# A change to a kernel

A Trainium2 kernel in Tile for eight cores. Each change is traced through the code before it is run; then its result is given, and at the end why.

## The inputs

From the reference program:

~~~python
kernel_name = 'mk_adaln_d1_jaxref_r8_fc2da2'
_drawn_inputs = setup_float32
def setup_float32(seed: int=0):
    np.random.seed(seed)
    _w = jnp.asarray
    def _L0_attn_setup():
        import math
        import jax, jax.numpy as jnp
        import numpy as np
        N_HEADS = 16
        LOCAL_HEADS = 8
        GLOBAL_HEADS = N_HEADS - LOCAL_HEADS
        WINDOW = 32
        NEG_INF = -1e+30
        key = jax.random.key(0)
        ks = jax.random.split(key, 6)
        B, S, E = (1, 512, 128)
        inp = {'hidden_states': jax.random.normal(ks[0], (B, S, E), dtype=jnp.float32), 'Wq': jax.random.normal(ks[1], (E, E), dtype=jnp.float32) * (1.0 / math.sqrt(E)), 'Wk': jax.random.normal(ks[2], (E, E), dtype=jnp.float32) * (1.0 / math.sqrt(E)), 'Wv': jax.random.normal(ks[3], (E, E), dtype=jnp.float32) * (1.0 / math.sqrt(E)), 'Wo': jax.random.normal(ks[4], (E, E), dtype=jnp.float32) * (1.0 / math.sqrt(E)), 'bo': jnp.zeros((E,), dtype=jnp.float32)}
        return inp
    _L0_attn_in = _L0_attn_setup()
    def _L0_ffn_setup():
        import jax, jax.numpy as jnp
        import numpy as np
        E = 16
        H = 128
        F = 256
        TOP_K = 1
        B, S = (2, 128)
        key = jax.random.key(0)
        ks = jax.random.split(key, 7)
        s = 0.02
        return {'hidden_states': jax.random.normal(ks[0], (B, S, H), jnp.float32), 'w_router': jax.random.normal(ks[1], (E, H), jnp.float32) * s, 'gate_up_proj': jax.random.normal(ks[2], (E, H, 2 * F), jnp.float32) * s, 'down_proj': jax.random.normal(ks[3], (E, F, H), jnp.float32) * s, 'w_gate': jax.random.normal(ks[4], (F, H), jnp.float32) * s, 'w_up': jax.random.normal(ks[5], (F, H), jnp.float32) * s, 'w_down': jax.random.normal(ks[6], (H, F), jnp.float32) * s}
    _L0_ffn_in = _L0_ffn_setup()
    _L0_c = _w((lambda *s: np.random.randn(*s).astype(np.float32) * 0.05)(4, 128))
    _L0_wmod = _w((lambda *s: np.random.randn(*s).astype(np.float32) * 0.05)(128, 6 * 128) * 128 ** (-0.5))
    _d = {'L0_attn_hidden_states': _L0_attn_in['hidden_states'], 'L0_attn_Wq': _L0_attn_in['Wq'], 'L0_attn_Wk': _L0_attn_in['Wk'], 'L0_attn_Wv': _L0_attn_in['Wv'], 'L0_attn_Wo': _L0_attn_in['Wo'], 'L0_attn_bo': _L0_attn_in['bo'], 'L0_ffn_w_router': _L0_ffn_in['w_router'], 'L0_ffn_gate_up_proj': _L0_ffn_in['gate_up_proj'], 'L0_ffn_down_proj': _L0_ffn_in['down_proj'], 'L0_ffn_w_gate': _L0_ffn_in['w_gate'], 'L0_ffn_w_up': _L0_ffn_in['w_up'], 'L0_ffn_w_down': _L0_ffn_in['w_down'], 'L0_c': _L0_c, 'L0_wmod': _L0_wmod}
    _x0 = _d['L0_attn_hidden_states']
    _d['L0_attn_hidden_states'] = jax.random.normal(jax.random.fold_in(jax.random.key(0), 1), (4, 1024, 128), dtype=_x0.dtype)
    del _x0
    return _d
def setup_float32(seed=0):
    import zlib
    import numpy as np
    out = dict(_drawn_inputs(seed))
    spreads = {'L0_attn_bo': (0.0, 0.324)}
    factors = {'L0_ffn_w_router': 8.0,
     'L0_ffn_gate_up_proj': 8.0,
     'L0_ffn_down_proj': 8.0,
     'L0_ffn_w_gate': 8.0,
     'L0_ffn_w_up': 8.0,
     'L0_ffn_w_down': 8.0}
    for name, (base, spread) in spreads.items():
        noise = np.random.default_rng([zlib.crc32(name.encode()), seed]).standard_normal(out[name].shape)
        drawn = base * np.exp(spread * noise) if base else spread * noise
        out[name] = jnp.asarray(drawn.astype(out[name].dtype))
    for name, factor in factors.items():
        out[name] = (out[name] * factor).astype(out[name].dtype)
    return out
def setup_inputs():
    return {k: jnp.asarray(v).astype(jnp.bfloat16) for k, v in setup_float32(0).items()}
~~~

## The kernel

This version passes the check below.

~~~python
import numpy as np
import ml_dtypes
import concourse.bass as bass
import concourse.tile as tile
from concourse import mybir
ACT = mybir.ActivationFunctionType
OP = mybir.AluOpType
AX = mybir.AxisListType
ET = mybir.EngineType
F32 = mybir.dt.float32
F16 = mybir.dt.float16
BF = mybir.dt.bfloat16
NEXP = 16
CAP = 48
RSQ8 = 1.0 / np.sqrt(8.0)
def input_shard_spec():
    ab = ("core_a", "core_b")
    return {
        "L0_attn_hidden_states": (ab, None, None),
        "L0_c": (ab, None),
    }
def _band_masks():
    m = np.zeros((2, 128, 496), np.float32)
    kk = (2 * (np.arange(128) % 64) + np.arange(128) // 64)[:, None]
    n = np.arange(80)[None]
    for c in range(2):
        t = 4 * (n // 2) + 2 * c + n % 2
        diag = (kk <= t)[:, :64]
        band = (kk <= t) & (kk >= t - 32)
        m[c, :, 0:192] = np.tile(diag, (1, 3))
        m[c, :, 192:272] = band
        m[c, :, 272:400] = np.tile(band[:, :64], (1, 2))
        m[c, :, 400:432] = np.tile(band[:, 64:80], (1, 2))
    return m.astype(ml_dtypes.bfloat16)
def _consts():
    p = np.arange(128)
    bf = np.zeros((128, 416), np.float32)
    bf[:, 0:128] = np.eye(128)
    bf[:, 128:256] = p[:, None] < p[None, :]
    bf[:, 256:384] = 1.0
    bf[:, 384:400] = 64.0 * (15 - np.arange(16))[None]
    bf[:, 400:416] = (p[:, None] // 8) == np.arange(16)[None]
    col = np.zeros((128, 18), np.float32)
    for j in range(4):
        col[:, j] = ((p % 32) // 8 == j) * RSQ8
    col[:, 4:12] = p[:, None] + 128.0 * np.arange(8)[None]
    col[:, 13] = 1.0
    col[:, 16] = 1.0
    hf = np.zeros((128, 128 + NEXP * CAP), np.float16)
    hf[:, 0:128] = np.eye(128)
    hf[:, 128:] = (64 * np.arange(NEXP)[:, None] + np.arange(CAP)[None]).reshape(1, -1)
    return bf.astype(ml_dtypes.bfloat16), col, hf
def kernel(tc, ins, outs):
    nc = tc.nc
    x = ins["L0_attn_hidden_states"]
    out = outs[0]
    V, S, G, T = nc.vector, nc.scalar, nc.gpsimd, nc.tensor
    cbf_np, col_np, chf_np = _consts()
    masks_d = nc.inline_tensor(_band_masks(), name="bandmasks")
    cbf_d = nc.inline_tensor(cbf_np, name="cbf")
    chf_d = nc.inline_tensor(chf_np, name="chf")
    colc_d = nc.inline_tensor(col_np, name="colc")
    with (
        tc.sbuf_pool(name="w", bufs=1) as W,
        tc.sbuf_pool(name="pt", bufs=8) as PTP,
        tc.sbuf_pool(name="pp", bufs=3) as PP,
        tc.psum_pool(name="ps2", bufs=2) as PS2,
        tc.psum_pool(name="pso", bufs=2) as PSO,
        tc.psum_pool(name="ps1", bufs=2) as PS1,
        tc.manual_schedule(engines={ET.PE, ET.Activation, ET.DVE, ET.Pool, ET.SP}),
    ):
        def sb(shape, dt, name):
            return W.tile(shape, dt, name=name)
        def two(shape, dt, name):
            return PS2.tile(shape, dt, name=name, tag="two")
        def one(shape, dt, name):
            return PS1.tile(shape, dt, name=name, tag="one")
        def obank(shape, dt, name):
            return PSO.tile(shape, dt, name=name, tag="o")
        xa = [sb([128, 4, 128], BF, f"xa{g}") for g in range(2)]
        wqkvo = sb([128, 4, 128], BF, "wqkvo")
        cT = sb([128, 1], BF, "cT")
        wmod = sb([128, 6, 128], BF, "wmod")
        chf = sb([128, 128 + NEXP * CAP], F16, "chf")
        cbf = sb([128, 416], BF, "cbf")
        colc_t = sb([128, 18], F32, "colc")
        mask = sb([128, 496], BF, "mask")
        xq = sb([128, 2, 2, 128], BF, "xq")
        boT = sb([128, 1], BF, "boT")
        wr = sb([16, 128], BF, "wr")
        wgu = sb([128, 4, 128], BF, "wgu")
        wd = sb([128, 256], BF, "wd")
        egu = sb([128, NEXP, 512], BF, "egu")
        edn = sb([128, NEXP, 2, 128], BF, "edn")
        wz = sb([128, 512], BF, "wz")
        V.memset(wz[:], 0.0)
        S.dma_start(out=cT[:], in_=ins["L0_c"].rearrange("o e -> e o"))
        for g in range(2):
            nc.sync.dma_start(
                out=xa[g][:].rearrange("p (b w) e -> p b (w e)", b=2),
                in_=x[0, 512 * g : 512 * g + 512, :].rearrange("(b p w) e -> p b (w e)", b=2, w=2),
            )
            if g == 0:
                S.dma_start(out=wmod[:], in_=ins["L0_wmod"].rearrange("k (j e) -> k j e", j=6))
                G.dma_start(out=chf[:, 0:128], in_=chf_d[:, 0:128])
                G.dma_start(out=cbf[:], in_=cbf_d[:, :])
        for n, k in ((1, "Wk"), (0, "Wq"), (2, "Wv")):
            nc.sync.dma_start(out=wqkvo[:, n, :], in_=ins["L0_attn_" + k][:, :])
        S.preload_act_table(ACT.Exp)
        G.dma_start(out=colc_t[:], in_=colc_d[:, :])
        par = nc.sync.snap(nc.sync.partition_id() % 2)
        nc.sync.dma_start(out=mask[:], in_=masks_d[bass.ds(par, 1), :, :])
        nc.sync.dma_start(
            out=xq[:].rearrange("p s w e -> p s (w e)"),
            in_=x[0].rearrange("(s i c w) e -> i s c (w e)", i=128, c=2, w=2)[:, :, bass.ds(par, 1), :],
        )
        G.dma_start(out=wqkvo[:, 3, :], in_=ins["L0_attn_Wo"][:, :])
        G.dma_start(out=boT[:], in_=ins["L0_attn_bo"].rearrange("(e o) -> e o", o=1))
        G.dma_start(out=wr[:], in_=ins["L0_ffn_w_router"][:, :])
        ident = cbf[:, 0:128]
        tri = cbf[:, 128:256]
        ones = cbf[:, 256:384]
        e64 = cbf[0:1, 384:400]
        idh = chf[:, 0:128]
        iota = chf[:, 128:]
        addv = colc_t[:, 12:18]
        va = [sb([128, 4, 16, 32], BF, f"va{g}") for g in range(2)]
        mhalf = sb([128, 4], F32, "mhalf")
        onesh = sb([1, 256], F16, "onesh")
        onesq = sb([128, 128], F16, "onesq")
        onesm = sb([128, 128], F32, "onesm")
        G.memset(mhalf[:], -0.5)
        V.memset(va[0][:], 0.0)
        V.memset(va[0][:, :, :, 8:9], 1.0)
        par_v = V.snap(V.partition_id() % 2)
        y = [sb([128, 8, 128], BF, f"y{h}") for h in range(2)]
        nt = [sb([128, 8, 4, 8], F16, f"nt{h}") for h in range(2)]
        th = sb([128, 1], F32, "th")
        sc16 = sb([128, 1], F16, "sc16")
        md = sb([128, 6], F32, "md")
        sg = sb([128, 2], F32, "sg")
        mg = sb([128, 2], F32, "mg")
        mdv = md[:].rearrange("p (a b) -> p a b", a=2)
        sa, ca1, ga = md[:, 0:1], md[:, 1:2], md[:, 2:3]
        sbm, cb1, gb = md[:, 3:4], md[:, 4:5], md[:, 5:6]
        xh = [sb([128, 4, 128], F16, f"xh{g}") for g in range(2)]
        st = sb([128, 8, 6], F32, "st")
        mv = sb([128, 8, 2], F32, "mv")
        rs = [sb([128, 4], F32, f"rs{g}") for g in range(2)]
        hT = [sb([128, 512], F16, f"hT{g}") for g in range(2)]
        wT = sb([128, 3, 128], F16, "wT")
        kT = [sb([128, 512], F16, f"kT{g}") for g in range(2)]
        qo = [sb([128, 256], F16, f"qo{g}") for g in range(2)]
        qm = [sb([128, 4, 256], F16, f"qm{g}") for g in range(2)]
        S.activation(th[:], cT[:], ACT.Tanh, scale=0.5)
        def spin(dst, n):
            for _ in range(n):
                T.matmul(dst, wz[:, 0:128], wz[:], start=True, stop=True, skip_group_check=True)
        warm = obank([128, 512], F32, "warm")
        spin(warm[:], 9)
        def stats(g):
            for j in range(4):
                V.bn_stats(st[:, 4 * g + j, :], xa[g][:, j, :])
            for j in range(4):
                V.bn_aggr(mv[:, 4 * g + j, :], st[:, 4 * g + j, :])
            V.tensor_scalar(rs[g][:], mv[:, 4 * g : 4 * g + 4, 1], 1e-5, None, OP.add)
            G.tensor_tensor(rs[g][:], rs[g][:], mhalf[:], OP.pow)
        def xhat(eng, g, j):
            eng.tensor_scalar(xh[g][:, j, :], xa[g][:, j, :], mv[:, 4 * g + j, 0:1], rs[g][:, j : j + 1], OP.subtract, OP.mult)
        stats(0)
        stats(1)
        V.scalar_tensor_tensor(sc16[:], th[:], 1.0, cT[:], OP.add, OP.mult)
        pw = one([128, 3, 128], BF, "pw")
        pm = one([128, 6], F32, "pm")
        for n in (1, 0):
            T.transpose(pw[:, n, :], wqkvo[:, n, :], ident)
        for j in range(6):
            T.matmul(pm[:, j : j + 1], wmod[:, j, :], sc16[:], start=True, stop=True)
        T.transpose(pw[:, 2, :], wqkvo[:, 2, :], ident)
        spin(warm[:], 3)
        V.scalar_tensor_tensor(md[:], pm[:], 0.5, addv, OP.mult, OP.add)
        nmr = sb([128, 1], F32, "nmr")
        V.scalar_tensor_tensor(nmr[:], mv[:, 3, 0:1], -1.0, rs[0][:, 3:4], OP.mult, OP.mult)
        for j in range(3):
            xhat(V, 0, j)
        for n in (1, 0):
            S.copy(
                wT[:, n, :].rearrange("p (r t x) -> p t r x", r=4, t=2),
                pw[:, n, :].rearrange("p (t r x) -> p t r x", t=2, r=4),
            )
        S.copy(wT[:, 2, :], pw[:, 2, :])
        S.activation(xh[0][:, 3, :], xa[0][:, 3, :], ACT.Identity, scale=rs[0][:, 3:4], bias=nmr[:])
        def own(pq):
            return pq.rearrange("p (b h w i c) -> p b h i w c", b=2, h=2, w=2, c=2)
        def qown(g, pq):
            for b in range(2):
                V.tensor_copy(
                    qo[g][:, 128 * b : 128 * b + 128].rearrange("p (h i w) -> p h i w", h=2, w=2),
                    own(pq)[:, b, :, :, :, bass.ds(par_v, 1)].rearrange("p h i w c -> p h i (w c)"),
                )
        def qmask(eng, g, j):
            eng.tensor_scalar(qm[g][:, j, :], qo[g][:], colc_t[:, j : j + 1], None, OP.mult)
        def vaug(g, pv):
            V.tensor_copy(va[g][:, :, :, 0:8], pv[:].rearrange("p j (h d) -> p j h d", d=8))
        def key(t, j):
            return t[:, 128 * (j % 4) : 128 * (j % 4) + 128]
        def tok(t):
            return t.rearrange("p (h w i) -> p w h i", h=2, w=2)
        def px_(t):
            return t.rearrange("p w (h i) -> p w h i", h=2)
        def vmm(g, pv):
            for j in range(4):
                T.matmul(pv[:, j, :], key(hT[g][:], j), wT[:, 2, :], start=True, stop=True)
        pxs = [one([128, 2, 128], F16, "px") for b in range(2)]
        for b in range(2):
            for w in range(2):
                T.transpose(pxs[b][:, w, :], xh[0][:, 2 * b + w, :], idh)
        for b in range(2):
            V.tensor_scalar(tok(hT[0][:, 256 * b : 256 * b + 256]), px_(pxs[b][:]), ca1, sa, OP.mult, OP.add)
        spin(warm[:], 1)
        pk0, pq0 = one([128, 512], F32, "pk0"), one([128, 512], F32, "pq0")
        for p, n in ((pq0, 0), (pk0, 1)):
            for b in range(2):
                T.matmul(p[:, 256 * b : 256 * b + 256], wT[:, n, :], hT[0][:, 256 * b : 256 * b + 256], start=True, stop=True)
        xhat(V, 1, 0)
        xhat(V, 1, 1)
        qown(0, pq0[:])
        S.copy(kT[0][:], pk0[:])
        for j in (2, 3):
            qmask(V, 0, j)
        xhat(V, 1, 2)
        xhat(V, 1, 3)
        pv0 = obank([128, 4, 128], F32, "pv0")
        vmm(0, pv0)
        spin(warm[:], 2)
        nc.sync.dma_start(out=wgu[:, 0:2, :], in_=ins["L0_ffn_w_gate"].rearrange("(a p) h -> p a h", p=128))
        nc.sync.dma_start(out=wgu[:, 2:4, :], in_=ins["L0_ffn_w_up"].rearrange("(a p) h -> p a h", p=128))
        nc.sync.dma_start(out=wd[:], in_=ins["L0_ffn_w_down"][:, :])
        nc.sync.dma_start(out=chf[:, 128:], in_=chf_d[:, 128:])
        for q in range(4):
            nc.sync.dma_start(
                out=egu[:, 4 * q : 4 * q + 4, :],
                in_=ins["L0_ffn_gate_up_proj"][4 * q : 4 * q + 4].rearrange("e h f -> h e f"),
            )
            if q % 2:
                r = q // 2
                nc.sync.dma_start(
                    out=edn[:, 8 * r : 8 * r + 8],
                    in_=ins["L0_ffn_down_proj"][8 * r : 8 * r + 8].rearrange("e (a p) h -> p e a h", p=128),
                )
        G.memset(onesh[:], 1.0)
        G.memset(onesq[:], 1.0)
        G.memset(onesm[:], 1.0 / 128.0)
        G.memset(va[1][:], 0.0)
        G.memset(va[1][:, :, :, 8:9], 1.0)
        for h in range(2):
            G.memset(y[h][:], 0.0)
        def chunks(h):
            j0 = 4 * h
            dg3 = []
            c = 192
            for k, j in enumerate((j0, j0 + 1, j0 + 3)):
                q0 = 64 * (j - j0)
                dg3.append((j, q0, 64, 64 * k))
                if q0 + 64 < 256:
                    dg3.append((j, q0 + 64, 192 - q0, c))
                    c += 192 - q0
            dg1 = [(u, j0 + 2, 128, 64, 64 * u) for u in range(2)] + [(u, j0 + 2, 192, 64, 128 + 64 * u) for u in range(2)]
            glob = {u: ("g3", 512, [(u,) + t for t in dg3]) for u in range(2)}
            loc0 = [(u, j0 + k, 64 * k, 80, 240 * u + 80 * k) for u in range(2) for k in range(3)]
            loc1 = [(u, j0 + 3, 192, 64, 64 * u) for u in range(2)]
            if h:
                loc1 += [(u, 3, 0, 16, 128 + 16 * u) for u in range(2)]
            l0, l1 = ("l0", 480, loc0), ("l1", 160 if h else 128, loc1)
            gm = ("g1", 256, dg1)
            if h == 0:
                return [l0, l1, glob[0], gm, glob[1]]
            full = {(u, k): ("gf", 512, [(u, 2 * k, 0, 256, 0), (u, 2 * k + 1, 0, 256, 256)]) for u in range(2) for k in range(2)}
            return [full[0, 0], full[0, 1], l0, l1, glob[0], gm, glob[1], full[1, 0], full[1, 1]]
        def scores(h, ch, rp, nspin=0):
            kind, width, items = ch
            ps = two([128, 2, 512], F32, "ps")
            loc = kind[0] == "l"
            spin(ps[:, 0, :], nspin)
            for u, j, q0, n, c0 in items:
                for rr in range(2):
                    r = 2 * rp + rr
                    rows = slice(32 * r, 32 * r + 32)
                    T.matmul(
                        ps[:, rr, c0 : c0 + n],
                        key(kT[j // 4][rows, :], j),
                        qm[h][rows, (2 if loc else 0) + u, q0 : q0 + n],
                        start=True,
                        stop=True,
                        tile_position=(32 * r, 0),
                        skip_group_check=True,
                    )
            return ps
        def expmask(h, ch, ps):
            kind, width, items = ch
            pt = PTP.tile([128, 2, 512], BF, name="pt", tag="pt")
            S.activation(pt[:, :, :width], ps[:, :, :width], ACT.Exp)
            return pt
        def domask(h, ch, pt):
            kind, width, items = ch
            eng = G if h and kind[0] == "g" else V
            if kind == "g3":
                eng.tensor_mul(pt[:, :, 0:192], pt[:, :, 0:192], mask[:, 0:192].unsqueeze(1).to_broadcast([128, 2, 192]))
            elif kind == "g1":
                eng.tensor_mul(pt[:, :, 0:128], pt[:, :, 0:128], mask[:, 0:128].unsqueeze(1).to_broadcast([128, 2, 128]))
            elif kind == "l0":
                for rr in range(2):
                    pv_ = pt[:, rr, :480].rearrange("p (m n) -> p m n", m=6)
                    eng.tensor_mul(pv_, pv_, mask[:, 192:272].unsqueeze(1).to_broadcast([128, 6, 80]))
            elif kind == "l1":
                mk = mask[:, 272 : 272 + width]
                eng.tensor_mul(pt[:, :, :width], pt[:, :, :width], mk.unsqueeze(1).to_broadcast([128, 2, width]))
        O = {}
        started = set()
        def pvmm(h, ch, pts):
            kind, width, items = ch
            t = 1 if kind[0] == "l" else 0
            if (h, t) not in O:
                O[h, t] = obank([128, 2, 256], F32, "po")
            po = O[h, t]
            for u, j, q0, n, c0 in items:
                for r in range(4):
                    T.matmul(
                        po[32 * r : 32 * r + 32, u, q0 : q0 + n],
                        va[j // 4][:, j % 4, 8 * t + 2 * r + u, :],
                        pts[r // 2][:, r % 2, c0 : c0 + n],
                        start=(h, t, r) not in started,
                        stop=False,
                        tile_position=(0, 32 * r),
                        skip_group_check=True,
                    )
                    started.add((h, t, r))
        def norm(h, t, us=(0, 1)):
            for k in ([us] if len(us) == 2 else [us]):
                u0, nu = k[0], len(k)
                xt = PP.tile([128, 2, 8, 32], F32, name="xt", tag="xt")
                V.transpose(xt[:, u0 : u0 + nu].rearrange("p u b x -> p (u b x)"), O[h, t][:, u0 : u0 + nu, :].rearrange("p u n -> p (u n)"))
                rl = PP.tile([128, 2, 8], F32, name="rl", tag="rl")
                V.reciprocal(rl[:, u0 : u0 + nu], xt[:, u0 : u0 + nu, :, 8])
                dst = nt[h][:, :, 2 * t + u0 : 2 * t + u0 + nu, :].rearrange("p b u d -> p u b d")
                V.tensor_mul(dst, xt[:, u0 : u0 + nu, :, 0:8], rl[:, u0 : u0 + nu].unsqueeze(3).to_broadcast([128, nu, 8, 8]))
        woh = sb([128, 128], F16, "woh")
        woT = sb([128, 128], F16, "woT")
        bogf = sb([128, 1], F32, "bogf")
        brow = sb([1, 128], F16, "brow")
        wrT = sb([128, 16], F32, "wrT")
        wrp = sb([128, 16], F32, "wrp")
        wrc = sb([128, 16], F32, "wrc")
        cB = sb([128, 16], F32, "cB")
        wds = sb([128, 256], BF, "wds")
        wgT = sb([128, 6, 128], BF, "wgT")
        dg = sb([128, 3, 128], F16, "dg")
        cbB = sb([128, 2, 128], F32, "cbB")
        gbB = sb([128, 128], BF, "gbB")
        eds = sb([128, NEXP, 2, 128], BF, "eds")
        bog = sb([128, 1], F16, "bog")
        def gates():
            V.tensor_scalar(sg[:], mdv[:, :, 2], 0.0, 2.0, OP.is_ge, OP.mult)
            V.tensor_scalar(sg[:], sg[:], -1.0, None, OP.add)
            V.tensor_mul(mg[:], sg[:], mdv[:, :, 2])
            V.tensor_scalar(mg[:], mg[:], 0.25, None, OP.max)
            V.tensor_mul(mdv[:, :, 2], sg[:], mg[:])
        def prep_a():
            G.tensor_scalar(
                woh[:].rearrange("p (r t x) -> p t r x", r=4, t=2),
                wqkvo[:, 3, :].rearrange("p (t r x) -> p t r x", t=2, r=4),
                ga,
                None,
                OP.mult,
            )
            G.tensor_tensor(bog[:], boT[:], ga, OP.mult)
            G.tensor_scalar(wds[:], wd[:], gb, 0.5, OP.mult, OP.mult)
            for k, v in enumerate((cb1, sbm, gb)):
                G.tensor_scalar(dg[:, k, :], idh, v, 0.5 if k == 2 else 1.0, OP.mult, OP.mult)
        def prep_b():
            pz = one([128, 512], F32, "pz")
            pzh = pz[:].bitcast(F16)
            pzb = pz[:].bitcast(BF)
            T.transpose(pzh[:, 0:128], woh[:], idh)
            T.transpose(pzb[:, 256:272], wr[:], ident[0:16, 0:16])
            T.matmul(pz[0:1, 256:384], bog[:], idh, start=True, stop=True)
            V.tensor_copy(woT[:], pzh[:, 0:128])
            V.tensor_copy(wrT[:], pzb[:, 256:272])
            V.tensor_copy(brow[:], pz[0:1, 256:384])
            V.tensor_scalar(wrp[:], wrT[:], cb1, None, OP.mult)
        def prep_c():
            pz = one([128, 2, 16], F32, "pz")
            T.matmul(pz[:, 0, :], onesm[:], wrp[:], start=True, stop=True)
            T.matmul(pz[:, 1, :], sbm.to_broadcast([128, 128]), wrT[:], start=True, stop=True)
            V.tensor_sub(wrc[:], wrp[:], pz[:, 0, :])
            V.tensor_copy(cB[:], pz[:, 1, :])
        def prep_d():
            pz = one([128, 6, 128], BF, "pz")
            for n in range(4):
                T.transpose(pz[:, n, :], wgu[:, n, :], ident)
            for n in range(2):
                T.transpose(pz[:, 4 + n, :], wds[:, 128 * n : 128 * n + 128], ident)
            V.tensor_copy(wgT[:], pz[:])
        def prep_e():
            pz = one([128, 3, 128], F32, "pz")
            T.matmul(pz[:], onesq[:], dg[:], start=True, stop=True)
            V.tensor_copy(cbB[:], pz[:, 0:2, :])
            V.tensor_copy(gbB[:], pz[:, 2, :])
        def edscale(k):
            G.tensor_tensor(
                eds[:, 2 * k : 2 * k + 2].rearrange("p e a h -> p (e a) h"),
                edn[:, 2 * k : 2 * k + 2].rearrange("p e a h -> p (e a) h"),
                gbB[:].unsqueeze(1).to_broadcast([128, 4, 128]),
                OP.mult,
            )
        mine = [sb([128, 2, 128], BF, f"mine{h}") for h in range(2)]
        def post(h):
            tail = h == 1
            attnT = sb([128, 256], F16, f"attnT{h}")
            V.transpose(attnT[:], nt[h][:].rearrange("p b s d -> p (b s d)"))
            aw = attnT[:].rearrange("p (i w) -> p w i", w=2)
            yield
            def residual(px1, first):
                for w in range(2):
                    T.matmul(px1[:, w, :], ident, xq[:, h, w, :], start=(first and w == 0), stop=False, skip_group_check=True)
                for w in range(2):
                    T.matmul(px1[:, w, :], onesh[:, 0:128], brow[:], start=False, stop=False, skip_group_check=True)
                for w in range(2):
                    T.matmul(px1[:, w, :], aw[:, w, :], woT[:], start=False, stop=False, skip_group_check=True)
            pxx = one([128, 4, 128], F32, "pxx")
            for w in range(2):
                T.matmul(pxx[:, w, :], xq[:, h, w, :], ident, start=(w == 0), stop=False, skip_group_check=True)
            T.matmul(pxx[:, 0:2, :], brow[:], onesh[:], start=False, stop=False, skip_group_check=True)
            T.matmul(pxx[:, 0:2, :], woT[:], aw, start=False, stop=False, skip_group_check=True)
            px1 = pxx[:, 2:4, :]
            residual(px1, False)
            x1T = sb([128, 2, 128], F32, f"x1T{h}")
            S.copy(x1T[:], pxx[:, 0:2, :])
            st2 = sb([128, 2, 6], F32, f"st2{h}")
            mv2 = sb([128, 2, 2], F32, f"mv2{h}")
            for w in range(2):
                V.bn_stats(st2[:, w, :], px1[:, w, :])
            for w in range(2):
                V.bn_aggr(mv2[:, w, :], st2[:, w, :])
            rs2 = sb([128, 2], F32, f"rs2{h}")
            V.tensor_scalar(rs2[:], mv2[:, :, 1], 1e-5, None, OP.add)
            G.tensor_tensor(rs2[:], rs2[:], mhalf[:, 0:2], OP.pow)
            xc = sb([128, 2, 128], F32, f"xc{h}")
            for w in range(2):
                V.scalar_tensor_tensor(xc[:, w, :], px1[:, w, :], mv2[:, w, 0:1], cbB[:, 0, :], OP.subtract, OP.mult)
            yield
            misc = one([128, 512], F32, "misc")
            pl = misc[:, 0:32].rearrange("p (w e) -> p w e", w=2)
            pp = misc[:, 32:64].rearrange("p (w e) -> p w e", w=2)
            for w in range(2):
                T.matmul(pl[:, w, :], x1T[:, w, :], wrc[:], start=(w == 0), stop=True, skip_group_check=True)
            T.matmul(pp[:], ones[0:1, :], e64.unsqueeze(1).to_broadcast([1, 2, 16]), start=False, stop=False, skip_group_check=True)
            lg = sb([128, 2, 16], F32, f"lg{h}")
            for w in range(2):
                V.scalar_tensor_tensor(lg[:, w, :], pl[:, w, :], rs2[:, w : w + 1], cB[:], OP.mult, OP.add)
            mx = sb([128, 2], F32, f"mx{h}")
            V.reduce_max(mx[:], lg[:], axis=AX.X)
            oh = sb([128, 2, 16], BF, f"oh{h}")
            V.tensor_tensor(oh[:], lg[:], mx[:].unsqueeze(2).to_broadcast([128, 2, 16]), OP.is_ge)
            sc2 = sb([128, 2], F32, f"sc2{h}")
            S.activation(sc2[:], mx[:], ACT.Tanh, scale=0.5)
            h2t = sb([128, 2, 128], F16, f"h2t{h}")
            for w in range(2):
                V.scalar_tensor_tensor(h2t[:, w, :], xc[:, w, :], rs2[:, w : w + 1], cbB[:, 1, :], OP.mult, OP.add)
            yield
            T.matmul(pp[:], tri, oh[:], start=False, stop=False, skip_group_check=True)
            T.matmul(pp[:, 1, :], ones, oh[:, 0, :], start=False, stop=False, skip_group_check=True)
            pht = misc[:, 256:384].bitcast(F16).rearrange("p (w t) -> p w t", w=2)
            for w in range(2):
                T.transpose(pht[:, w, :], h2t[:, w, :], idh)
            V.tensor_scalar(sc2[:], sc2[:], 1.0, 0.5, OP.add, OP.mult)
            sl = sb([128, 2, 16], F32, f"sl{h}")
            V.tensor_mul(sl[:], pp[:], oh[:])
            slot = sb([128, 2], F32, f"slot{h}")
            V.reduce_max(slot[:], sl[:], axis=AX.X)
            slh = sb([128, 2], F16, f"slh{h}")
            V.tensor_copy(slh[:], slot[:])
            dsp = sb([128, 2, NEXP * CAP], F16, f"dsp{h}")
            for w in range(2):
                V.tensor_scalar(dsp[:, w, :], iota, slot[:, w : w + 1], sc2[:, w : w + 1], OP.is_equal, OP.mult)
            h2b = sb([128, 2, 128], BF, f"h2b{h}")
            S.copy(h2b[:], pht)
            yield
            pss = one([128, 2, 128], F32, "pss")
            for w in range(2):
                T.matmul(pss[:, w, :], slh[:, w : w + 1].to_broadcast([128, 128]), idh, start=True, stop=True)
            slr = sb([128, 2, 128], F16, f"slr{h}")
            (S.copy if tail else V.tensor_copy)(slr[:], pss[:])
            h2f = h2b[:].rearrange("p w t -> p (w t)")
            hs = sb([128, 2, 256], BF, f"hs{h}")
            def shared(a):
                pgs = (two if tail else one)([128, 2, 256], F32, "pgs")
                for m in range(2):
                    T.matmul(pgs[:, m, :], wgT[:, 2 * m + a, :], h2f, start=True, stop=True)
                silu(hs[:, a, :], pgs[:, 0, :], pgs[:, 1, :], [128, 256])
            def silu(dst, gate, up, shape):
                if tail:
                    se = PP.tile(shape, BF, name="se", tag="se")
                    S.activation(se[:], gate, ACT.Silu)
                    V.scalar_tensor_tensor(dst, up, 2.0, se[:], OP.mult, OP.mult)
                else:
                    tt = PP.tile(shape, BF, name="tt", tag="tt")
                    S.activation(tt[:], gate, ACT.Tanh, scale=0.5)
                    t1 = PP.tile(shape, F32, name="t1", tag="t1")
                    V.scalar_tensor_tensor(t1[:], tt[:], 1.0, gate, OP.add, OP.mult)
                    V.tensor_mul(dst, t1[:], up)
            xg = sb([128, NEXP * CAP], BF, f"xg{h}")
            def gather(k):
                cols = slice(0, 384) if k == 0 else slice(384, 768)
                pg = one([128, 384], F32, "pg")
                for w in range(2):
                    T.matmul(pg[:], h2t[:, w, :], dsp[:, w, cols], start=(w == 0), stop=(w == 1))
                if tail and k:
                    S.copy(xg[:, cols], pg[:])
                else:
                    V.tensor_copy(xg[:, cols], pg[:])
            cmb = sb([128, 8, 256], BF, f"cmb{h}")
            def mkcmb(g):
                V.tensor_scalar(cmb[:, g, :], slr[:].rearrange("p w t -> p (w t)"), colc_t[:, 4 + g : 5 + g], None, OP.is_equal)
            shared(0)
            yield
            gather(0)
            yield
            shared(1)
            yield
            gather(1)
            yield
            pcs = []
            def sdown():
                pc = obank([128, 2, 128], F32, "pc")
                pcs.append(pc)
                residual(pc, True)
                for w in range(2):
                    for a in range(2):
                        T.matmul(
                            pc[:, w, :],
                            hs[:, a, 128 * w : 128 * w + 128],
                            wgT[:, 4 + a, :],
                            start=False,
                            stop=False,
                            skip_group_check=True,
                        )
            def gateup(pgu, n0, n):
                for ee in range(n):
                    k = n0 + ee
                    for f in range(4):
                        T.matmul(
                            pgu[f // 2][:, f % 2, CAP * ee : CAP * ee + CAP],
                            egu[:, 15 - k, 128 * f : 128 * f + 128],
                            xg[:, CAP * k : CAP * k + CAP],
                            start=True,
                            stop=True,
                            skip_group_check=True,
                        )
            def down(py, he, n0, n):
                for ee in range(n):
                    k = n0 + ee
                    for a in range(2):
                        T.matmul(
                            py[64 * (k % 2) : 64 * (k % 2) + CAP, ee // 2, :],
                            he[:, a, CAP * ee : CAP * ee + CAP],
                            (eds if tail else edn)[:, 15 - k, a, :],
                            start=(a == 0),
                            stop=(a == 1),
                            skip_group_check=True,
                        )
                for hf in range(2):
                    ps_ = slice(64 * hf, 64 * hf + CAP)
                    yd = y[h][ps_, n0 // 2 : (n0 + n) // 2, :]
                    if tail:
                        S.copy(yd, py[ps_])
                    else:
                        V.tensor_mul(yd, py[ps_], gbB[ps_].unsqueeze(1).to_broadcast([CAP, n // 2, 128]))
            def combine(g0, g1):
                pc = pcs[0]
                for g in range(g0, g1):
                    for w in range(2):
                        T.matmul(
                            pc[:, w, :], cmb[:, g, 128 * w : 128 * w + 128], y[h][:, g, :], start=False, stop=False, skip_group_check=True
                        )
            if not tail:
                mkcmb(0), mkcmb(1)
                prev = None
                for b in range(8):
                    tb = one([128, 512], F32, "tb")
                    gt = tb[:, 0:192].rearrange("p (f n) -> p f n", f=2)
                    up = tb[:, 192:384].rearrange("p (f n) -> p f n", f=2)
                    gateup((gt, up), 2 * b, 2)
                    he = PP.tile([128, 2, 2 * CAP], BF, name="he", tag="he")
                    silu(he[:], gt, up, [128, 2, 2 * CAP])
                    if b == 0:
                        sdown()
                    if 2 <= b < 8:
                        mkcmb(b)
                    if prev:
                        down(prev[0][:, 384:512].unsqueeze(1), prev[1], 2 * b - 2, 2)
                    if b > 1:
                        combine(b - 2, b - 1)
                    prev = (tb, he)
                    yield
                down(prev[0][:, 384:512].unsqueeze(1), prev[1], 14, 2)
                combine(6, 7)
                yield
                combine(7, 8)
            else:
                hes = {}
                def batch(b):
                    pgu = two([128, 2, 512], F32, "pgu")
                    gt, up = (pgu[:, m, 0:384].rearrange("p (f n) -> p f n", f=2) for m in range(2))
                    gateup((gt, up), 4 * b, 4)
                    hes[b] = PP.tile([128, 2, 4 * CAP], BF, name="he4", tag="he4")
                    silu(hes[b][:], gt, up, [128, 2, 4 * CAP])
                batch(0)
                mkcmb(0), mkcmb(1)
                sdown()
                for b in range(1, 4):
                    batch(b)
                    mkcmb(2 * b), mkcmb(2 * b + 1)
                    py = one([128, 2, 128], F32, "py")
                    down(py, hes[b - 1], 4 * b - 4, 4)
                    if b > 1:
                        combine(2 * b - 4, 2 * b - 2)
                py = one([128, 2, 128], F32, "py")
                down(py, hes[3], 12, 4)
                combine(4, 6)
                combine(6, 8)
            yield
            (S.copy if tail else V.tensor_copy)(mine[h][:], pcs[0][:])
            yield
        every = [sb([128, 8, 2, 128], BF, f"every{h}") for h in range(2)]
        def send(h):
            with tc.collective(replica_groups=[list(range(8))], shared_outs=[every[h][:]], sems=1) as cc:
                (recv,) = cc.sems
                cc.remote_dma_broadcast_einops(every[h][:], mine[h][:], remote_sem=recv, repeat="R p w e -> S p R w e")
                cc.wait_inc(recv, 16, acquire=[every[h][:]])
            for k in range(2):
                eng = (nc.sync, nc.scalar)[k if h else 0]
                eng.dma_start(
                    out=out[2 * k : 2 * k + 2, 512 * h : 512 * h + 512, :].rearrange("b (i c w) e -> i b (c w e)", i=128, c=2, w=2),
                    in_=every[h][:, 4 * k : 4 * k + 4].rearrange("p (b c) w e -> p b (c w e)", b=2),
                )
        def step0():
            for j in (0, 1):
                qmask(V, 0, j)
            vaug(0, pv0)
        def step1():
            gates()
        def step2():
            p = one([128, 4, 128], F16, "px1")
            for j in range(4):
                T.transpose(p[:, j, :], xh[1][:, j, :], idh)
            for b in range(2):
                S.activation(
                    tok(hT[1][:, 256 * b : 256 * b + 256]), px_(p[:, 2 * b : 2 * b + 2, :]), ACT.Identity, scale=ca1, bias=sa
                )
            prep_a()
        def step4():
            pq = one([128, 512], F32, "pq1")
            T.matmul(pq[:], wT[:, 0, :], hT[1][:], start=True, stop=True)
            qown(1, pq[:])
            for j in range(4):
                qmask(V, 1, j)
        def step5():
            pk = one([128, 512], F32, "pk1")
            T.matmul(pk[:], wT[:, 1, :], hT[1][:], start=True, stop=True)
            V.tensor_copy(kT[1][:], pk[:])
        def step6():
            pv1 = one([128, 4, 128], F32, "pv1")
            vmm(1, pv1)
            vaug(1, pv1)
        steps = {0: step0, 1: step1, 2: step2, 4: step4, 5: step5, 6: step6, 8: prep_b, 9: prep_c, 10: prep_e, 11: prep_d}
        pairs = [(h, ch) for h in range(2) for ch in chunks(h)]
        pa = post(0)
        done = []
        state = {"ek": 0, "a": False}
        def pv_pop(k):
            h, ch = pairs[k]
            pvmm(h, ch, done[k])
            if ch[0] == "l1":
                norm(h, 1)
            if h == 0 and k == 4:
                norm(0, 0)
                state["a"] = True
        slots = [(k, h, ch, rp) for k, (h, ch) in enumerate(pairs) for rp in range(2)]
        nxt = scores(slots[0][1], slots[0][2], 0)
        for i, (k, h, ch, rp) in enumerate(slots):
            ps = nxt
            if rp == 0:
                done.append([])
            done[k].append(expmask(h, ch, ps))
            if i + 1 < len(slots):
                nxt = scores(*slots[i + 1][1:], 2 if i < 12 else 1)
            if rp == 0 and k >= 2:
                pv_pop(k - 2)
            if i in steps:
                steps[i]()
            domask(h, ch, done[k][-1])
            if i >= 12 and state["ek"] < 8:
                edscale(state["ek"])
                state["ek"] += 1
            if state["a"]:
                next(pa, None)
        S.preload_act_table(ACT.Silu)
        pv_pop(len(pairs) - 2)
        pv_pop(len(pairs) - 1)
        norm(1, 0)
        pb = post(1)
        next(pb)
        next(pb)
        for _ in pa:
            pass
        send(0)
        for _ in pb:
            pass
        send(1)
~~~

## The check

Each version is built for the chip and then run in the instruction-level simulator with its race detector on. The run must end, and the outputs must be finite and agree with the reference within bounds. A version can fail by a data race, a semaphore race, a deadlock, NaN or inf, wrong values, a read of memory that it has not written, or a refusal by the build. The simulator fills memory that was never written with NaN and refuses most reads of bytes that still belong to an earlier tile. Tile gives a tile its slot at its first write; tiles of one tag take their slots in the order in which the code first writes them, while other ready work may be reordered; a deadlock over slots is found when the kernel is built.

## Change 1, to the kernel above

~~~diff
--- before.py
+++ after.py
@@ -20,17 +20,16 @@
         "L0_c": (ab, None),
     }
 def _band_masks():
-    m = np.zeros((2, 128, 496), np.float32)
+    m = np.zeros((2, 128, 304), np.float32)
     kk = (2 * (np.arange(128) % 64) + np.arange(128) // 64)[:, None]
     n = np.arange(80)[None]
     for c in range(2):
         t = 4 * (n // 2) + 2 * c + n % 2
-        diag = (kk <= t)[:, :64]
         band = (kk <= t) & (kk >= t - 32)
-        m[c, :, 0:192] = np.tile(diag, (1, 3))
-        m[c, :, 192:272] = band
-        m[c, :, 272:400] = np.tile(band[:, :64], (1, 2))
-        m[c, :, 400:432] = np.tile(band[:, 64:80], (1, 2))
+        m[c, :, 0:64] = (kk <= t)[:, :64]
+        m[c, :, 64:144] = band
+        m[c, :, 144:272] = np.tile(band[:, :64], (1, 2))
+        m[c, :, 272:304] = np.tile(band[:, 64:80], (1, 2))
     return m.astype(ml_dtypes.bfloat16)
 def _consts():
     p = np.arange(128)
@@ -65,7 +64,8 @@
         tc.sbuf_pool(name="pt", bufs=8) as PTP,
         tc.sbuf_pool(name="pp", bufs=3) as PP,
         tc.psum_pool(name="ps2", bufs=2) as PS2,
-        tc.psum_pool(name="pso", bufs=2) as PSO,
+        tc.psum_pool(name="pso", bufs=1) as PSO,
+        tc.psum_pool(name="pss", bufs=1) as PSS,
         tc.psum_pool(name="ps1", bufs=2) as PS1,
         tc.manual_schedule(engines={ET.PE, ET.Activation, ET.DVE, ET.Pool, ET.SP}),
     ):
@@ -75,6 +75,8 @@
             return PS2.tile(shape, dt, name=name, tag="two")
         def one(shape, dt, name):
             return PS1.tile(shape, dt, name=name, tag="one")
+        def spare(shape, dt, name):
+            return PSS.tile(shape, dt, name=name, tag="spare")
         def obank(shape, dt, name):
             return PSO.tile(shape, dt, name=name, tag="o")
         xa = [sb([128, 4, 128], BF, f"xa{g}") for g in range(2)]
@@ -84,7 +86,7 @@
         chf = sb([128, 128 + NEXP * CAP], F16, "chf")
         cbf = sb([128, 416], BF, "cbf")
         colc_t = sb([128, 18], F32, "colc")
-        mask = sb([128, 496], BF, "mask")
+        mask = sb([128, 304], BF, "mask")
         xq = sb([128, 2, 2, 128], BF, "xq")
         boT = sb([128, 1], BF, "boT")
         wr = sb([16, 128], BF, "wr")
@@ -156,7 +158,7 @@
         def spin(dst, n):
             for _ in range(n):
                 T.matmul(dst, wz[:, 0:128], wz[:], start=True, stop=True, skip_group_check=True)
-        warm = obank([128, 512], F32, "warm")
+        warm = spare([128, 512], F32, "warm")
         spin(warm[:], 9)
         def stats(g):
             for j in range(4):
@@ -255,7 +257,7 @@
         G.memset(va[1][:, :, :, 8:9], 1.0)
         for h in range(2):
             G.memset(y[h][:], 0.0)
-        def chunks(h):
+        def groups(h):
             j0 = 4 * h
             dg3 = []
             c = 192
@@ -265,76 +267,83 @@
                 if q0 + 64 < 256:
                     dg3.append((j, q0 + 64, 192 - q0, c))
                     c += 192 - q0
-            dg1 = [(u, j0 + 2, 128, 64, 64 * u) for u in range(2)] + [(u, j0 + 2, 192, 64, 128 + 64 * u) for u in range(2)]
-            glob = {u: ("g3", 512, [(u,) + t for t in dg3]) for u in range(2)}
-            loc0 = [(u, j0 + k, 64 * k, 80, 240 * u + 80 * k) for u in range(2) for k in range(3)]
-            loc1 = [(u, j0 + 3, 192, 64, 64 * u) for u in range(2)]
+            def pair(kind, items):
+                return (kind, [[(2 * rp + rr,) + it for it in items for rr in range(2)] for rp in range(2)])
+            glob = [pair("g3", [(u,) + t for t in dg3]) for u in range(2)]
+            l0 = pair("l0", [(u, j0 + k, 64 * k, 80, 240 * u + 80 * k) for u in range(2) for k in range(3)])
+            w1 = 160 if h else 128
+            l1 = [(2 * rp + rr, u, j0 + 3, 192, 64, w1 * rp + 64 * u) for rp in range(2) for u in range(2) for rr in range(2)]
             if h:
-                loc1 += [(u, 3, 0, 16, 128 + 16 * u) for u in range(2)]
-            l0, l1 = ("l0", 480, loc0), ("l1", 160 if h else 128, loc1)
-            gm = ("g1", 256, dg1)
+                l1 += [(2 * rp + rr, u, 3, 0, 16, w1 * rp + 128 + 16 * u) for rp in range(2) for u in range(2) for rr in range(2)]
+            g1 = [
+                (2 * rp + rr, u, j0 + 2, 128 + 64 * o, 64, 256 * o + 128 * rp + 64 * u)
+                for o in range(2)
+                for rp in range(2)
+                for u in range(2)
+                for rr in range(2)
+            ]
+            loc = [l0, ("l1", [l1])]
             if h == 0:
-                return [l0, l1, glob[0], gm, glob[1]]
-            full = {(u, k): ("gf", 512, [(u, 2 * k, 0, 256, 0), (u, 2 * k + 1, 0, 256, 256)]) for u in range(2) for k in range(2)}
-            return [full[0, 0], full[0, 1], l0, l1, glob[0], gm, glob[1], full[1, 0], full[1, 1]]
-        def scores(h, ch, rp, nspin=0):
-            kind, width, items = ch
+                return loc + [glob[0], ("g1", [g1]), glob[1]]
+            full = [
+                [pair("gf", [(u, 2 * k, 0, 256, 0), (u, 2 * k + 1, 0, 256, 256)]) for k in range(2)] for u in range(2)
+            ]
+            return loc + full[0] + [glob[0], ("g1", [g1]), glob[1]] + full[1]
+        def width(unit):
+            return max(it[5] + it[4] for it in unit)
+        def scores(h, kind, unit):
             ps = two([128, 2, 512], F32, "ps")
-            loc = kind[0] == "l"
-            spin(ps[:, 0, :], nspin)
-            for u, j, q0, n, c0 in items:
-                for rr in range(2):
-                    r = 2 * rp + rr
-                    rows = slice(32 * r, 32 * r + 32)
-                    T.matmul(
-                        ps[:, rr, c0 : c0 + n],
-                        key(kT[j // 4][rows, :], j),
-                        qm[h][rows, (2 if loc else 0) + u, q0 : q0 + n],
-                        start=True,
-                        stop=True,
-                        tile_position=(32 * r, 0),
-                        skip_group_check=True,
-                    )
+            for r, u, j, q0, n, c0 in unit:
+                rows = slice(32 * r, 32 * r + 32)
+                T.matmul(
+                    ps[:, r % 2, c0 : c0 + n],
+                    key(kT[j // 4][rows, :], j),
+                    qm[h][rows, (2 if kind[0] == "l" else 0) + u, q0 : q0 + n],
+                    start=True,
+                    stop=True,
+                    tile_position=(32 * r, 0),
+                    skip_group_check=True,
+                )
             return ps
-        def expmask(h, ch, ps):
-            kind, width, items = ch
+        def expo(unit, ps):
             pt = PTP.tile([128, 2, 512], BF, name="pt", tag="pt")
-            S.activation(pt[:, :, :width], ps[:, :, :width], ACT.Exp)
+            w = width(unit)
+            S.activation(pt[:, :, :w], ps[:, :, :w], ACT.Exp)
             return pt
-        def domask(h, ch, pt):
-            kind, width, items = ch
+        def domask(h, kind, unit, pt):
+            w = width(unit)
             eng = G if h and kind[0] == "g" else V
-            if kind == "g3":
-                eng.tensor_mul(pt[:, :, 0:192], pt[:, :, 0:192], mask[:, 0:192].unsqueeze(1).to_broadcast([128, 2, 192]))
-            elif kind == "g1":
-                eng.tensor_mul(pt[:, :, 0:128], pt[:, :, 0:128], mask[:, 0:128].unsqueeze(1).to_broadcast([128, 2, 128]))
+            if kind in ("g3", "g1"):
+                m = 3 if kind == "g3" else 4
+                v = pt[:, :, 0 : 64 * m].rearrange("p a (m n) -> p a m n", m=m)
+                eng.tensor_mul(v, v, mask[:, 0:64].unsqueeze(1).unsqueeze(1).to_broadcast([128, 2, m, 64]))
             elif kind == "l0":
-                for rr in range(2):
-                    pv_ = pt[:, rr, :480].rearrange("p (m n) -> p m n", m=6)
-                    eng.tensor_mul(pv_, pv_, mask[:, 192:272].unsqueeze(1).to_broadcast([128, 6, 80]))
+                v = pt[:, :, :480].rearrange("p a (m n) -> p a m n", m=6)
+                eng.tensor_mul(v, v, mask[:, 64:144].unsqueeze(1).unsqueeze(1).to_broadcast([128, 2, 6, 80]))
             elif kind == "l1":
-                mk = mask[:, 272 : 272 + width]
-                eng.tensor_mul(pt[:, :, :width], pt[:, :, :width], mk.unsqueeze(1).to_broadcast([128, 2, width]))
+                v = pt[:, :, :w].rearrange("p a (m n) -> p a m n", m=2)
+                mk = mask[:, 144 : 144 + w // 2]
+                eng.tensor_mul(v, v, mk.unsqueeze(1).unsqueeze(1).to_broadcast([128, 2, 2, w // 2]))
         O = {}
         started = set()
-        def pvmm(h, ch, pts):
-            kind, width, items = ch
+        def pvmm(h, kind, units, pts):
             t = 1 if kind[0] == "l" else 0
             if (h, t) not in O:
                 O[h, t] = obank([128, 2, 256], F32, "po")
             po = O[h, t]
-            for u, j, q0, n, c0 in items:
-                for r in range(4):
-                    T.matmul(
-                        po[32 * r : 32 * r + 32, u, q0 : q0 + n],
-                        va[j // 4][:, j % 4, 8 * t + 2 * r + u, :],
-                        pts[r // 2][:, r % 2, c0 : c0 + n],
-                        start=(h, t, r) not in started,
-                        stop=False,
-                        tile_position=(0, 32 * r),
-                        skip_group_check=True,
-                    )
-                    started.add((h, t, r))
+            items = [(it, pts[x]) for x, unit in enumerate(units) for it in unit]
+            items.sort(key=lambda a: (a[0][1], a[0][2], a[0][3], a[0][0]))
+            for (r, u, j, q0, n, c0), pt in items:
+                T.matmul(
+                    po[32 * r : 32 * r + 32, u, q0 : q0 + n],
+                    va[j // 4][:, j % 4, 8 * t + 2 * r + u, :],
+                    pt[:, r % 2, c0 : c0 + n],
+                    start=(h, t, r) not in started,
+                    stop=False,
+                    tile_position=(0, 32 * r),
+                    skip_group_check=True,
+                )
+                started.add((h, t, r))
         def norm(h, t, us=(0, 1)):
             for k in ([us] if len(us) == 2 else [us]):
                 u0, nu = k[0], len(k)
@@ -525,14 +534,13 @@
             shared(0)
             yield
             gather(0)
+            gather(1)
             yield
             shared(1)
-            yield
-            gather(1)
             yield
             pcs = []
             def sdown():
-                pc = obank([128, 2, 128], F32, "pc")
+                pc = spare([128, 2, 128], F32, "pc")
                 pcs.append(pc)
                 residual(pc, True)
                 for w in range(2):
@@ -673,41 +681,49 @@
             pv1 = one([128, 4, 128], F32, "pv1")
             vmm(1, pv1)
             vaug(1, pv1)
-        steps = {0: step0, 1: step1, 2: step2, 4: step4, 5: step5, 6: step6, 8: prep_b, 9: prep_c, 10: prep_e, 11: prep_d}
-        pairs = [(h, ch) for h in range(2) for ch in chunks(h)]
+        steps = {0: step0, 1: step1, 2: step2, 3: step4, 4: step5, 5: step6, 6: prep_b, 7: prep_c, 8: prep_e, 9: prep_d}
+        grp = [(h,) + g for h in range(2) for g in groups(h)]
+        slots = [(k, x) for k, (h, kind, units) in enumerate(grp) for x in range(len(units))]
+        last = {k: i for i, (k, x) in enumerate(slots)}
         pa = post(0)
-        done = []
-        state = {"ek": 0, "a": False}
-        def pv_pop(k):
-            h, ch = pairs[k]
-            pvmm(h, ch, done[k])
-            if ch[0] == "l1":
+        done = [[] for _ in grp]
+        state = {"ek": 0, "a": False, "pv": 0}
+        def pv_pop():
+            k = state["pv"]
+            state["pv"] += 1
+            h, kind, units = grp[k]
+            pvmm(h, kind, units, done[k])
+            if kind == "l1":
                 norm(h, 1)
-            if h == 0 and k == 4:
+            if k == 4:
                 norm(0, 0)
                 state["a"] = True
-        slots = [(k, h, ch, rp) for k, (h, ch) in enumerate(pairs) for rp in range(2)]
-        nxt = scores(slots[0][1], slots[0][2], 0)
-        for i, (k, h, ch, rp) in enumerate(slots):
+        def sc_(i):
+            k, x = slots[i]
+            return scores(grp[k][0], grp[k][1], grp[k][2][x])
+        nxt = sc_(0)
+        for i, (k, x) in enumerate(slots):
+            h, kind, units = grp[k]
             ps = nxt
-            if rp == 0:
-                done.append([])
-            done[k].append(expmask(h, ch, ps))
+            pt = expo(units[x], ps)
+            done[k].append(pt)
             if i + 1 < len(slots):
-                nxt = scores(*slots[i + 1][1:], 2 if i < 12 else 1)
-            if rp == 0 and k >= 2:
-                pv_pop(k - 2)
+                nxt = sc_(i + 1)
+            if last[state["pv"]] <= i - 2:
+                pv_pop()
             if i in steps:
                 steps[i]()
-            domask(h, ch, done[k][-1])
-            if i >= 12 and state["ek"] < 8:
+            domask(h, kind, units[x], pt)
+            if i >= 10 and state["ek"] < 8:
                 edscale(state["ek"])
                 state["ek"] += 1
             if state["a"]:
                 next(pa, None)
+            if i < 14:
+                spin(warm[:], 1)
         S.preload_act_table(ACT.Silu)
-        pv_pop(len(pairs) - 2)
-        pv_pop(len(pairs) - 1)
+        while state["pv"] < len(grp):
+            pv_pop()
         norm(1, 0)
         pb = post(1)
         next(pb)
~~~

### Trace

1. The diff, hunk by hunk.
 - `_band_masks`: 496 columns become 304; the mask blocks move to 0:64, 64:144, 144:272 and 272:304.
 - Pools: `pso` goes from 2 to 1 buffer, and a new PSUM pool `pss` with tag "spare" and 1 buffer is added.
 - `mask` tile: 304 columns. `warm` moves to `spare`.
 - `chunks` becomes `groups`. `l1` and `g1` become one unit holding all four heads `r`. For half 1 the local groups come first.
 - `scores`, `expo`, `domask`, `pvmm`: they iterate over units; the spins into `ps` are gone and the PV items are sorted.
 - `post`: `gather(1)` joins `gather(0)`'s section; `pc` comes from `spare`.
 - Driver: new `steps` numbering, slots, pop rule and edscale start, and `spin(warm[:], 1)` while `i < 14`.

2. PSUM space. `two` is [128,2,512] F32, 2 banks times 2 buffers = 4. `pso` 1, `pss` 1, `ps1` 2. The total is 8 banks of 8, so it fits.

3. Slot table. Half 0 is l0 (0,1), l1 (2), g3 (3,4), g1 (5), g3 (6,7). Half 1 is l0 (8,9), l1 (10), gf (11,12), gf (13,14), g3 (15,16), g1 (17), g3 (18,19), gf (20,21), gf (22,23). That gives 24 slots and 14 groups. With `last[state["pv"]] <= i - 2`, pops come at i=3 (k0), 4 (k1), 6 (k2), 7 (k3), 9 (k4), 11 (k5), 12 (k6), 14, 16, 18, 19, 21 and 23 (k12). k13 is popped after the loop, so `last` is never indexed past 13.

4. Does the single `o` buffer deadlock? Its tiles in order are `pv0`, O[0,1], O[0,0], O[1,1], O[1,0]. `pv0` is last read by `vaug(0, pv0)` at i=0, and O[0,1] is first written at i=3. `norm(0, 1)` is emitted in the k1 pop at i=4, and O[0,0] is first written at i=6. `norm(0, 0)` comes at i=9, and O[1,1] starts at i=11. `norm(1, 1)` comes at i=12, and O[1,0] starts at i=14. Each last reader precedes the next first write in program order. Moving the local groups ahead of `full` is what makes this true, so there is no cycle.

5. Does `pc` wait on `warm` while a later spin still needs it? `state["a"]` is set at i=9, and `next(pa, None)` runs from i=9. The sections end after attnT, xc, h2t, h2b, shared(0), the two gathers and shared(1); that is seven. The eighth `next`, at i=16, reaches b=0 and `sdown()`. The last `spin(warm[:], 1)` is at i=13, so `warm` is finished first. The second `pc` is written only after `for _ in pa` has emitted the copy to `mine[0]`. It closes.

6. The `one` tag. The fifteenth `next`, at i=23, is b=7, with `tb7` still held for `down`. `post(1)` then takes one tile, `pxx`, in `tb6`'s slot. `tb6` was released by `down` at b=7. The rest of `pa` allocates no `one` tile, so there is no cycle. The moved `gather(1)` needs only `h2t` and `dsp`, both made earlier.

7. Producers against the new step numbers. `hT[1]` is made at i=2, `qm[1]` at 3, `kT[1]` at 4 and `va[1]` at 5. The first half-1 scores are emitted at i=7 for slot 8. `woT` and `brow` come at 6, `wrc` at 7, `cbB` and `gbB` at 8, `wgT` at 9. `pxx` needs them from i=10 and `edscale` from i=10. All are in order.

8. Mask values. g1 columns are `256 * o + 128 * rp + 64 * u`, so columns 0:256 are the four diagonal blocks (o=0) and m=4 copies of `mask[:, 0:64]` cover them. For l1, `w` is 256 or 320, halves of 128 or 160, and `mask[:, 144 : 144 + w // 2]` ends at 272 or 304. l0 has six blocks of 80 from 64:144. Widths: g3 512, l0 480, g1 512; every column read by the exp is written in both banks. The views carry three free dims, as does the `nt` multiply in `norm`. Values are right.

9. `pvmm`. The sort key `(u, j, q0, r)` visits the four column tiles in turn, each on its own 32 output partitions, so these are different quadrants of one bank. All use the full 128 contraction rows. The first matmul of each `r` has `start`; it clears only its quadrant's bits, and later columns overwrite and then add. It closes.

10. `pt` holding: at i=13, units 11 to 13 are unconsumed, far below 8.

11. `scores`. The output is `ps[:, r % 2, c0 : c0 + n]` with `tile_position=(32 * r, 0)`. Each `ps[:, b, :]` is 512 F32 = 2 KiB, exactly one bank. In an l0, g3 or gf unit, `pair` fixes `rp`: the unit holds r=0,1 or r=2,3, so each bank sees exactly one row tile. What does a merged unit do?

12. Slot 2, l1 of half 0, in order: (r0,u0) to bank 0 cols 0:64, (r1,u0) to bank 1 cols 0:64, (r0,u1) to bank 0 cols 64:128, (r1,u1) to bank 1 cols 64:128, (r2,u0) to bank 0 cols 128:192, (r3,u0) to bank 1 cols 128:192, (r2,u1), (r3,u1). Row tiles 0 and 2 both write bank 0, and row tiles 1 and 3 both write bank 1, on all 128 partitions, so in all quadrants. The columns differ, but a bank conflict does not depend on addresses.

13. Does anything order (r0,u1) before (r2,u0)? They are two instructions apart on PE, with no wait between them. The Trainium skill, TensorE page, says matmuls on distinct row groups run concurrently, with starts about 4 ns apart. Ending in program order does not keep their streams from overlapping. The PSUM page says different row tiles cannot access the same bank at once, that software must synchronise them, and that doing so raises the collision error, or gives silently wrong sums at 1 or 2 columns. Here each matmul writes 64 columns (or 16 in half 1's l1). Tile's dependencies between two TensorE instructions into one tile are only queue order, which does not cover row tiles.

14. Do the other merged units repeat it? g1 at slots 5 and 17 goes r0,r1,r0,r1,r2,r3,r2,r3 for o=0 and then r0 again for o=1, so bank 0 switches 0 to 2, 2 to 0 and 0 to 2. Slot 10 does the same with its 64- and 16-column pieces. Before the change every unit kept a single `rp`, so no bank had two row tiles. The removed spins wrote `ps[:, 0, :]` through all 128 rows, overlapping every row tile, and guarded nothing here.

15. Weighing. Slots, deadlock, masks, producers and space all close. The remaining finding is that in slot 2, the first merged unit, two row tiles write one PSUM bank with nothing between them, and again in slots 5, 10 and 17. The instruction order makes this present on every schedule. The forecast is a PSUM bank conflict, reported as a race between the r0/r2 (or r1/r3) score matmuls. The doubt is only whether the detector models row-tile concurrency.

Verdict before the run: it fails with a data race (chance of passing: 14 in 100).

### Result

The version failed with a data race.

~~~text
concourse.bass_interp.WorkerRaceCondition: Worker process crashed during simulation: 1 (exit code 1), 2 (exit code 1), 3 (exit code 1), 4 (exit code 1), 5 (exit code 1), 6 (exit code 1), 7 (exit code 1), 8 (exit code 1)
Worker 1 raised bass_rust.PsumBankConflict: PSUM bank conflict (core 0): PE WRITE(ps_346) and the earlier PE WRITE(ps_346) both use PSUM bank 0, partitions 0-31, and nothing orders them: the earlier instruction is PE instruction #128 and engine PE is only synchronized with PE instructions through #96. PSUM collision: two Tensor Engine matmuls from different row tiles (stationary operands at SBUF partitions 0 and 64, tiling mode 32x128) write the same PSUM bank quadrant (partitions 0-127 and 0-127) without ordering. The PE array runs different row tiles of one tiling mode concurrently; on trn2  [cut]
Prior Instruction I-349 :  PE Matmult out=[dt.float32@ps_346_set+64:[[1024, 128], [1, 64]]] in=[dt.float16@qm0_186_set+960:[[1024, 32], [1, 64]], dt.float16@kT0_182_set+384:[[512, 32], [1, 128]]] start_tensor_calc=True stop_tensor_calc=True tile_size=(32, 128) tile_position=(0, 0) ldweights=False  layer=timed_kernel
Current Instruction I-351 :  PE Matmult out=[dt.float32@ps_346_set+128:[[1024, 128], [1, 64]]] in=[dt.float16@qm0_186_set+66240:[[1024, 32], [1, 64]], dt.float16@kT0_182_set+33152:[[512, 32], [1, 128]]] start_tensor_calc=True stop_tensor_calc=True tile_size=(32, 128) tile_position=(64, 0) ldweights=False  layer=timed_kernel
Prior Instruction Traceback:
File "kernel.py", line 711, in kernel
nxt = sc_(i + 1)
File "kernel.py", line 703, in sc_
return scores(grp[k][0], grp[k][1], grp[k][2][x])
File "kernel.py", line 298, in scores
T.matmul(
~~~

## Trying a fix

Steps 12 to 14 found it: in `ps_346`, I-349 (row tile 0, column 64) and I-351 (row tile 64, column 128) write bank 0 unordered. A repair must keep one row tile per bank; pairing `l1` with `g1` per `rp` keeps 24 slots and covers both merged kinds.

~~~diff
--- before.py
+++ after.py
@@ -273,21 +273,15 @@
             l0 = pair("l0", [(u, j0 + k, 64 * k, 80, 240 * u + 80 * k) for u in range(2) for k in range(3)])
             w1 = 160 if h else 128
-            l1 = [(2 * rp + rr, u, j0 + 3, 192, 64, w1 * rp + 64 * u) for rp in range(2) for u in range(2) for rr in range(2)]
+            l1 = [(u, j0 + 3, 192, 64, 64 * u) for u in range(2)]
             if h:
-                l1 += [(2 * rp + rr, u, 3, 0, 16, w1 * rp + 128 + 16 * u) for rp in range(2) for u in range(2) for rr in range(2)]
-            g1 = [
-                (2 * rp + rr, u, j0 + 2, 128 + 64 * o, 64, 256 * o + 128 * rp + 64 * u)
-                for o in range(2)
-                for rp in range(2)
-                for u in range(2)
-                for rr in range(2)
-            ]
-            loc = [l0, ("l1", [l1])]
+                l1 += [(u, 3, 0, 16, 128 + 16 * u) for u in range(2)]
+            g1 = [(2 + u, j0 + 2, 128 + 64 * o, 64, w1 + 128 * o + 64 * u) for o in range(2) for u in range(2)]
+            loc = [l0, pair("l1", l1 + g1)]
             if h == 0:
-                return loc + [glob[0], ("g1", [g1]), glob[1]]
+                return loc + glob
             full = [
                 [pair("gf", [(u, 2 * k, 0, 256, 0), (u, 2 * k + 1, 0, 256, 256)]) for k in range(2)] for u in range(2)
             ]
-            return loc + full[0] + [glob[0], ("g1", [g1]), glob[1]] + full[1]
+            return loc + full[0] + glob + full[1]
         def width(unit):
             return max(it[5] + it[4] for it in unit)
@@ -299,5 +293,5 @@
                     ps[:, r % 2, c0 : c0 + n],
                     key(kT[j // 4][rows, :], j),
-                    qm[h][rows, (2 if kind[0] == "l" else 0) + u, q0 : q0 + n],
+                    qm[h][rows, ((2 if kind[0] == "l" else 0) + u) % 4, q0 : q0 + n],
                     start=True,
                     stop=True,
@@ -314,6 +308,6 @@
             w = width(unit)
             eng = G if h and kind[0] == "g" else V
-            if kind in ("g3", "g1"):
-                m = 3 if kind == "g3" else 4
+            if kind == "g3":
+                m = 3
                 v = pt[:, :, 0 : 64 * m].rearrange("p a (m n) -> p a m n", m=m)
                 eng.tensor_mul(v, v, mask[:, 0:64].unsqueeze(1).unsqueeze(1).to_broadcast([128, 2, m, 64]))
@@ -322,17 +316,19 @@
                 eng.tensor_mul(v, v, mask[:, 64:144].unsqueeze(1).unsqueeze(1).to_broadcast([128, 2, 6, 80]))
             elif kind == "l1":
-                v = pt[:, :, :w].rearrange("p a (m n) -> p a m n", m=2)
-                mk = mask[:, 144 : 144 + w // 2]
-                eng.tensor_mul(v, v, mk.unsqueeze(1).unsqueeze(1).to_broadcast([128, 2, 2, w // 2]))
+                w1 = w - 256
+                v = pt[:, :, :w1]
+                eng.tensor_mul(v, v, mask[:, 144 : 144 + w1].unsqueeze(1).to_broadcast([128, 2, w1]))
+                v = pt[:, :, w1 : w1 + 128].rearrange("p a (m n) -> p a m n", m=2)
+                eng.tensor_mul(v, v, mask[:, 0:64].unsqueeze(1).unsqueeze(1).to_broadcast([128, 2, 2, 64]))
         O = {}
         started = set()
-        def pvmm(h, kind, units, pts):
-            t = 1 if kind[0] == "l" else 0
+        def pvmm(h, t, units, pts, u0=0):
             if (h, t) not in O:
                 O[h, t] = obank([128, 2, 256], F32, "po")
             po = O[h, t]
-            items = [(it, pts[x]) for x, unit in enumerate(units) for it in unit]
+            items = [(it, pts[x]) for x, unit in enumerate(units) for it in unit if it[1] // 2 == u0 // 2]
             items.sort(key=lambda a: (a[0][1], a[0][2], a[0][3], a[0][0]))
             for (r, u, j, q0, n, c0), pt in items:
+                u -= u0
                 T.matmul(
                     po[32 * r : 32 * r + 32, u, q0 : q0 + n],
@@ -693,8 +689,9 @@
             state["pv"] += 1
             h, kind, units = grp[k]
-            pvmm(h, kind, units, done[k])
+            pvmm(h, 1 if kind[0] == "l" else 0, units, done[k])
             if kind == "l1":
                 norm(h, 1)
-            if k == 4:
+                pvmm(h, 0, units, done[k], 2)
+            if k == 3:
                 norm(0, 0)
                 state["a"] = True
~~~

Every unit now holds one `rp`, so each bank sees one row tile. Mixed units are 384 or 416 columns wide. Slots stay 24, groups become 12, and `norm(0, 0)` stays at i=9. The single `o` buffer holds because `norm(h, 1)` precedes the first write of `O[h, 0]`. At most four `pt` tiles wait. The risk is an index slip in the mixed items, or a fault further on that the crash hid. Chance of passing: 84 in 100.

The patched version passed the check.

The run confirms that the build and the simulated results pass with one `rp` per unit; the patched version was not run on a chip. The patch cures the fault without a wait added for it. The try's "must keep one row tile per bank" is stricter than the rule: two row tiles may write one bank if something orders their writes. It gives up single-unit `l1` and `g1`, moves half 1's `g1` diagonal mask from `G` to `V`, and makes each `g1` PV group wait in the same pop for `norm(h, 1)`. No hunk was tested alone.

## Why change 1 failed

The deciding rule is on the Trainium skill's PSUM page: different row tiles may not write one bank × quadrant at the same time, disjoint columns included, and software must order them. Before the change, `r = 2 * rp + rr` with `ps[:, rr, ...]` gave each bank the score matmuls of only one row tile in each unit.

A chip would be harmed too: the same page records error 1004 for such matmuls of at least 4 fp32 columns.

The trace in hindsight. Steps 11 to 14 carried the verdict, and they hold. Recounted and correct are the 24 slots and 14 groups, pops from i=3 to i=23, the eighth `next` at i=16, and 8 PSUM banks.

The result settles step 15's doubt whether the detector models row-tile concurrency: it does. The repeats in slots 5, 10 and 17 (step 14) follow from the code but were not reached, since the simulation stopped at the first pair. The patched version has none of them, because every unit there comes from `pair`; it keeps 24 slots, now in 12 groups.

To carry over. When row-tiled matmuls are regrouped to fill fewer PSUM tiles, list for each bank the start rows of the stationary operands in issue order. Two different row tiles of one tiling mode in one bank × quadrant need ordering even at disjoint columns.
